# Starting credits on the layer-1 hand-back semaphores, and the guard on reloading the layer-1 context

A Trainium2 kernel in raw Bass, reviewed for correctness before it was run.

## The reference

~~~python
import numpy as np
import jax
import jax.numpy as jnp
def _softmax(x, axis=-1):
    return jax.nn.softmax(x, axis=axis)
def _gelu(x):
    return jax.nn.gelu(x, approximate=True)
def _silu(x):
    return jax.nn.silu(x)
def _sigmoid(x):
    return jax.nn.sigmoid(x)
def _layernorm(x, axis=-1, eps=1e-05):
    m = jnp.mean(x, axis=axis, keepdims=True)
    v = jnp.var(x, axis=axis, keepdims=True)
    return (x - m) / jnp.sqrt(v + eps)
def _scatter_add(tgt, idx, src, axis=0):
    return tgt.at[idx].add(src)
def _segment_sum(src, seg, n):
    return jax.ops.segment_sum(src, seg, n)
kernel_name = 'mk_xattn_seq_d2_seqx_r8_5adaed'
def setup_inputs(seed: int=0):
    np.random.seed(seed)
    _w = jnp.asarray
    def _rec_inputs():
        import jax
        import jax.numpy as jnp
        _rk = jax.random.key(seed)
        x = -1.394e-06 + 0.9999 * jax.random.normal(jax.random.fold_in(_rk, 1), (4, 256, 128), jnp.float32)
        _lenS = 256 - jax.random.randint(jax.random.fold_in(_rk, 7), (4,), 0, max(1, 256 // 4) + 1, jnp.int32)
        _lenS2 = 512 - jax.random.randint(jax.random.fold_in(_rk, 8), (4,), 0, max(1, 512 // 4) + 1, jnp.int32)
        _ctx_1024P = jax.random.normal(jax.random.fold_in(_rk, 11), (4, 16, 128), jnp.float32)
        _ctx_1024c = jax.random.dirichlet(jax.random.fold_in(_rk, 511), 0.3 * jnp.ones((16,), jnp.float32), (4, 512))
        _ctx_1024t = jnp.einsum('bsk,bkd->bsd', _ctx_1024c, _ctx_1024P)
        _ctx_1024t = _ctx_1024t * jax.lax.rsqrt(jnp.mean(jnp.square(_ctx_1024t)) + 1e-12) * 0.953939
        ctx_1024 = 0.000241658 + 0.999772 * (_ctx_1024t + 0.3 * jax.random.normal(jax.random.fold_in(_rk, 611), (4, 512, 128), jnp.float32))
        return (x, ctx_1024)
    x, ctx_1024 = _rec_inputs()
    def _L0_xattn_setup():
        import jax, jax.numpy as jnp
        import numpy as np
        D = 128
        H = 16
        DF = 4 * D
        LQ, LKV, B = (256, 512, 2)
        EPS = 1e-05
        def _ln(x, g, b):
            mu = jnp.mean(x, axis=-1, keepdims=True)
            var = jnp.mean(jnp.square(x - mu), axis=-1, keepdims=True)
            return (x - mu) * jax.lax.rsqrt(var + EPS) * g + b
        def _mha(q, k, v, wq, wk, wv, wo):
            q = q @ wq.T
            k = k @ wk.T
            v = v @ wv.T
            b, lq, _ = q.shape
            lv = v.shape[1]
            qh = q.reshape(b, lq, H, -1).transpose(0, 2, 1, 3)
            kh = k.reshape(b, lv, H, -1).transpose(0, 2, 1, 3)
            vh = v.reshape(b, lv, H, -1).transpose(0, 2, 1, 3)
            dh = qh.shape[-1]
            scores = jnp.einsum('bhqd,bhkd->bhqk', qh, kh) / jnp.sqrt(jnp.float32(dh))
            attn = jax.nn.softmax(scores, axis=-1)
            o = jnp.einsum('bhqk,bhkd->bhqd', attn, vh)
            o = o.transpose(0, 2, 1, 3).reshape(b, lq, -1)
            return o @ wo.T
        key = jax.random.key(seed)
        kid = [0]
        def nrm(shape, s=1.0):
            kid[0] += 1
            return jax.random.normal(jax.random.fold_in(key, kid[0]), shape, dtype=jnp.float32) * s
        inp = {'q': nrm((B, LQ, D)), 'k': nrm((B, LKV, D)), 'v': nrm((B, LKV, D)), 'sa_wq': nrm((D, D), 0.02), 'sa_wk': nrm((D, D), 0.02), 'sa_wv': nrm((D, D), 0.02), 'sa_wo': nrm((D, D), 0.02), 'ca_wq': nrm((D, D), 0.02), 'ca_wk': nrm((D, D), 0.02), 'ca_wv': nrm((D, D), 0.02), 'ca_wo': nrm((D, D), 0.02), 'g_sa': jnp.ones((D,), jnp.float32), 'b_sa': jnp.zeros((D,), jnp.float32), 'g_qca': jnp.ones((D,), jnp.float32), 'b_qca': jnp.zeros((D,), jnp.float32), 'g_kca': jnp.ones((D,), jnp.float32), 'b_kca': jnp.zeros((D,), jnp.float32), 'g_vca': jnp.ones((D,), jnp.float32), 'b_vca': jnp.zeros((D,), jnp.float32), 'g_out': jnp.ones((D,), jnp.float32), 'b_out': jnp.zeros((D,), jnp.float32), 'ffn_w1': nrm((DF, D), 0.02), 'ffn_b1': jnp.zeros((DF,), jnp.float32), 'ffn_w2': nrm((D, DF), 0.02), 'ffn_b2': jnp.zeros((D,), jnp.float32)}
        return inp
    _L0_xattn_all = _L0_xattn_setup()
    _L0_xattn_in = {k: v for k, v in _L0_xattn_all.items() if k in ('sa_wq', 'sa_wk', 'sa_wv', 'sa_wo', 'ca_wq', 'ca_wk', 'ca_wv', 'ca_wo', 'g_sa', 'b_sa', 'g_qca', 'b_qca', 'g_kca', 'b_kca', 'g_vca', 'b_vca', 'g_out', 'b_out', 'ffn_w1', 'ffn_b1', 'ffn_w2', 'ffn_b2')}
    del _L0_xattn_all
    def _L1_xattn_setup():
        import jax, jax.numpy as jnp
        import numpy as np
        MODEL_DIM = 128
        HEAD_SIZE = 64
        N_HEADS = MODEL_DIM // HEAD_SIZE
        HIDDEN = 4 * MODEL_DIM
        B, S = (4, 256)
        def _mha(x, ctx, wq, wk, wv, wo):
            b, s, d = x.shape
            t = ctx.shape[1]
            q = (x @ wq).reshape(b, s, N_HEADS, HEAD_SIZE)
            k = (ctx @ wk).reshape(b, t, N_HEADS, HEAD_SIZE)
            v = (ctx @ wv).reshape(b, t, N_HEADS, HEAD_SIZE)
            scores = jnp.einsum('bqhd,bkhd->bhqk', q, k) / jnp.sqrt(jnp.float32(HEAD_SIZE)).astype(x.dtype)
            attn = jax.nn.softmax(scores, axis=-1)
            out = jnp.einsum('bhqk,bkhd->bqhd', attn, v).reshape(b, s, d)
            return out @ wo
        def _swiglu(x, wg, wu, wd):
            return jax.nn.silu(x @ wg) * (x @ wu) @ wd
        key = jax.random.key(seed)
        ks = jax.random.split(key, 20)
        sc = 0.02
        d, h = (MODEL_DIM, HIDDEN)
        return {'x': jax.random.normal(ks[0], (B, S, d), dtype=jnp.float32), 'y': jax.random.normal(ks[1], (B, S, d), dtype=jnp.float32), 'sa_wq': jax.random.normal(ks[2], (d, d), dtype=jnp.float32) * sc, 'sa_wk': jax.random.normal(ks[3], (d, d), dtype=jnp.float32) * sc, 'sa_wv': jax.random.normal(ks[4], (d, d), dtype=jnp.float32) * sc, 'sa_wo': jax.random.normal(ks[5], (d, d), dtype=jnp.float32) * sc, 'samlp_wg': jax.random.normal(ks[6], (d, h), dtype=jnp.float32) * sc, 'samlp_wu': jax.random.normal(ks[7], (d, h), dtype=jnp.float32) * sc, 'samlp_wd': jax.random.normal(ks[8], (h, d), dtype=jnp.float32) * sc, 'ca_wq': jax.random.normal(ks[9], (d, d), dtype=jnp.float32) * sc, 'ca_wk': jax.random.normal(ks[10], (d, d), dtype=jnp.float32) * sc, 'ca_wv': jax.random.normal(ks[11], (d, d), dtype=jnp.float32) * sc, 'ca_wo': jax.random.normal(ks[12], (d, d), dtype=jnp.float32) * sc, 'camlp_wg': jax.random.normal(ks[13], (d, h), dtype=jnp.float32) * sc, 'camlp_wu': jax.random.normal(ks[14], (d, h), dtype=jnp.float32) * sc, 'camlp_wd': jax.random.normal(ks[15], (h, d), dtype=jnp.float32) * sc}
    _L1_xattn_all = _L1_xattn_setup()
    _L1_xattn_in = {k: v for k, v in _L1_xattn_all.items() if k in ('sa_wq', 'sa_wk', 'sa_wv', 'sa_wo', 'samlp_wg', 'samlp_wu', 'samlp_wd', 'ca_wq', 'ca_wk', 'ca_wv', 'ca_wo', 'camlp_wg', 'camlp_wu', 'camlp_wd')}
    del _L1_xattn_all
    return {'x': x, 'ctx_1024': ctx_1024, 'L0_xattn_sa_wq': _L0_xattn_in['sa_wq'], 'L0_xattn_sa_wk': _L0_xattn_in['sa_wk'], 'L0_xattn_sa_wv': _L0_xattn_in['sa_wv'], 'L0_xattn_sa_wo': _L0_xattn_in['sa_wo'], 'L0_xattn_ca_wq': _L0_xattn_in['ca_wq'], 'L0_xattn_ca_wk': _L0_xattn_in['ca_wk'], 'L0_xattn_ca_wv': _L0_xattn_in['ca_wv'], 'L0_xattn_ca_wo': _L0_xattn_in['ca_wo'], 'L0_xattn_g_sa': _L0_xattn_in['g_sa'], 'L0_xattn_b_sa': _L0_xattn_in['b_sa'], 'L0_xattn_g_qca': _L0_xattn_in['g_qca'], 'L0_xattn_b_qca': _L0_xattn_in['b_qca'], 'L0_xattn_g_kca': _L0_xattn_in['g_kca'], 'L0_xattn_b_kca': _L0_xattn_in['b_kca'], 'L0_xattn_g_vca': _L0_xattn_in['g_vca'], 'L0_xattn_b_vca': _L0_xattn_in['b_vca'], 'L0_xattn_g_out': _L0_xattn_in['g_out'], 'L0_xattn_b_out': _L0_xattn_in['b_out'], 'L0_xattn_ffn_w1': _L0_xattn_in['ffn_w1'], 'L0_xattn_ffn_b1': _L0_xattn_in['ffn_b1'], 'L0_xattn_ffn_w2': _L0_xattn_in['ffn_w2'], 'L0_xattn_ffn_b2': _L0_xattn_in['ffn_b2'], 'L1_xattn_sa_wq': _L1_xattn_in['sa_wq'], 'L1_xattn_sa_wk': _L1_xattn_in['sa_wk'], 'L1_xattn_sa_wv': _L1_xattn_in['sa_wv'], 'L1_xattn_sa_wo': _L1_xattn_in['sa_wo'], 'L1_xattn_samlp_wg': _L1_xattn_in['samlp_wg'], 'L1_xattn_samlp_wu': _L1_xattn_in['samlp_wu'], 'L1_xattn_samlp_wd': _L1_xattn_in['samlp_wd'], 'L1_xattn_ca_wq': _L1_xattn_in['ca_wq'], 'L1_xattn_ca_wk': _L1_xattn_in['ca_wk'], 'L1_xattn_ca_wv': _L1_xattn_in['ca_wv'], 'L1_xattn_ca_wo': _L1_xattn_in['ca_wo'], 'L1_xattn_camlp_wg': _L1_xattn_in['camlp_wg'], 'L1_xattn_camlp_wu': _L1_xattn_in['camlp_wu'], 'L1_xattn_camlp_wd': _L1_xattn_in['camlp_wd']}
def reference(x, ctx_1024, L0_xattn_sa_wq, L0_xattn_sa_wk, L0_xattn_sa_wv, L0_xattn_sa_wo, L0_xattn_ca_wq, L0_xattn_ca_wk, L0_xattn_ca_wv, L0_xattn_ca_wo, L0_xattn_g_sa, L0_xattn_b_sa, L0_xattn_g_qca, L0_xattn_b_qca, L0_xattn_g_kca, L0_xattn_b_kca, L0_xattn_g_vca, L0_xattn_b_vca, L0_xattn_g_out, L0_xattn_b_out, L0_xattn_ffn_w1, L0_xattn_ffn_b1, L0_xattn_ffn_w2, L0_xattn_ffn_b2, L1_xattn_sa_wq, L1_xattn_sa_wk, L1_xattn_sa_wv, L1_xattn_sa_wo, L1_xattn_samlp_wg, L1_xattn_samlp_wu, L1_xattn_samlp_wd, L1_xattn_ca_wq, L1_xattn_ca_wk, L1_xattn_ca_wv, L1_xattn_ca_wo, L1_xattn_camlp_wg, L1_xattn_camlp_wu, L1_xattn_camlp_wd):
    import jax
    import jax.numpy as jnp
    def _L0_xattn_ref(q, k, v, sa_wq, sa_wk, sa_wv, sa_wo, ca_wq, ca_wk, ca_wv, ca_wo, g_sa, b_sa, g_qca, b_qca, g_kca, b_kca, g_vca, b_vca, g_out, b_out, ffn_w1, ffn_b1, ffn_w2, ffn_b2):
        import jax, jax.numpy as jnp
        import numpy as np
        D = 128
        H = 16
        DF = 4 * D
        LQ, LKV, B = (256, 512, 2)
        EPS = 1e-05
        def _ln(x, g, b):
            mu = jnp.mean(x, axis=-1, keepdims=True)
            var = jnp.mean(jnp.square(x - mu), axis=-1, keepdims=True)
            return (x - mu) * jax.lax.rsqrt(var + EPS) * g + b
        def _mha(q, k, v, wq, wk, wv, wo):
            q = q @ wq.T
            k = k @ wk.T
            v = v @ wv.T
            b, lq, _ = q.shape
            lv = v.shape[1]
            qh = q.reshape(b, lq, H, -1).transpose(0, 2, 1, 3)
            kh = k.reshape(b, lv, H, -1).transpose(0, 2, 1, 3)
            vh = v.reshape(b, lv, H, -1).transpose(0, 2, 1, 3)
            dh = qh.shape[-1]
            scores = jnp.einsum('bhqd,bhkd->bhqk', qh, kh) / jnp.sqrt(jnp.float32(dh))
            attn = jax.nn.softmax(scores, axis=-1)
            o = jnp.einsum('bhqk,bhkd->bhqd', attn, vh)
            o = o.transpose(0, 2, 1, 3).reshape(b, lq, -1)
            return o @ wo.T
        q = _ln(q, g_sa, b_sa)
        q = q + _mha(q, q, q, sa_wq, sa_wk, sa_wv, sa_wo)
        q = _ln(q, g_qca, b_qca)
        k = _ln(k, g_kca, b_kca)
        v = _ln(v, g_vca, b_vca)
        q = q[..., :D] + _mha(q, k, v, ca_wq, ca_wk, ca_wv, ca_wo)
        h = _ln(q, g_out, b_out)
        h = jax.nn.relu(h @ ffn_w1.T + ffn_b1) @ ffn_w2.T + ffn_b2
        return q + h
    def _L1_xattn_ref(x, y, sa_wq, sa_wk, sa_wv, sa_wo, samlp_wg, samlp_wu, samlp_wd, ca_wq, ca_wk, ca_wv, ca_wo, camlp_wg, camlp_wu, camlp_wd):
        import jax, jax.numpy as jnp
        import numpy as np
        MODEL_DIM = 128
        HEAD_SIZE = 64
        N_HEADS = MODEL_DIM // HEAD_SIZE
        HIDDEN = 4 * MODEL_DIM
        B, S = (4, 256)
        def _mha(x, ctx, wq, wk, wv, wo):
            b, s, d = x.shape
            t = ctx.shape[1]
            q = (x @ wq).reshape(b, s, N_HEADS, HEAD_SIZE)
            k = (ctx @ wk).reshape(b, t, N_HEADS, HEAD_SIZE)
            v = (ctx @ wv).reshape(b, t, N_HEADS, HEAD_SIZE)
            scores = jnp.einsum('bqhd,bkhd->bhqk', q, k) / jnp.sqrt(jnp.float32(HEAD_SIZE)).astype(x.dtype)
            attn = jax.nn.softmax(scores, axis=-1)
            out = jnp.einsum('bhqk,bkhd->bqhd', attn, v).reshape(b, s, d)
            return out @ wo
        def _swiglu(x, wg, wu, wd):
            return jax.nn.silu(x @ wg) * (x @ wu) @ wd
        x = x + _mha(x, x, sa_wq, sa_wk, sa_wv, sa_wo)
        x = x + _swiglu(x, samlp_wg, samlp_wu, samlp_wd)
        x = x + _mha(x, y, ca_wq, ca_wk, ca_wv, ca_wo)
        x = x + _swiglu(x, camlp_wg, camlp_wu, camlp_wd)
        return x
    x = _L0_xattn_ref(x, ctx_1024, ctx_1024, L0_xattn_sa_wq, L0_xattn_sa_wk, L0_xattn_sa_wv, L0_xattn_sa_wo, L0_xattn_ca_wq, L0_xattn_ca_wk, L0_xattn_ca_wv, L0_xattn_ca_wo, L0_xattn_g_sa, L0_xattn_b_sa, L0_xattn_g_qca, L0_xattn_b_qca, L0_xattn_g_kca, L0_xattn_b_kca, L0_xattn_g_vca, L0_xattn_b_vca, L0_xattn_g_out, L0_xattn_b_out, L0_xattn_ffn_w1, L0_xattn_ffn_b1, L0_xattn_ffn_w2, L0_xattn_ffn_b2)
    x = _L1_xattn_ref(x, ctx_1024, L1_xattn_sa_wq, L1_xattn_sa_wk, L1_xattn_sa_wv, L1_xattn_sa_wo, L1_xattn_samlp_wg, L1_xattn_samlp_wu, L1_xattn_samlp_wd, L1_xattn_ca_wq, L1_xattn_ca_wk, L1_xattn_ca_wv, L1_xattn_ca_wo, L1_xattn_camlp_wg, L1_xattn_camlp_wu, L1_xattn_camlp_wd)
    return x
_drawn_inputs = setup_inputs
def setup_inputs(seed=0):
    import zlib
    import numpy as np
    out = dict(_drawn_inputs(seed))
    spreads = {'L0_xattn_g_sa': (1.0, 0.2),
     'L0_xattn_b_sa': (0.0, 0.1),
     'L0_xattn_g_qca': (1.0, 0.2),
     'L0_xattn_b_qca': (0.0, 0.1),
     'L0_xattn_g_kca': (1.0, 0.6),
     'L0_xattn_b_kca': (0.0, 2.0),
     'L0_xattn_g_vca': (1.0, 0.6),
     'L0_xattn_b_vca': (0.0, 0.8),
     'L0_xattn_g_out': (1.0, 0.6),
     'L0_xattn_b_out': (0.0, 0.8),
     'L0_xattn_ffn_b1': (0.0, 0.291),
     'L0_xattn_ffn_b2': (0.0, 0.1)}
    factors = {'L0_xattn_sa_wq': 8.0,
     'L0_xattn_sa_wk': 8.0,
     'L0_xattn_sa_wv': 8.0,
     'L0_xattn_sa_wo': 8.0,
     'L0_xattn_ca_wq': 8.0,
     'L0_xattn_ca_wk': 8.0,
     'L1_xattn_sa_wq': 8.0,
     'L1_xattn_sa_wk': 8.0,
     'L1_xattn_sa_wv': 6.063,
     'L1_xattn_sa_wo': 6.711,
     'L1_xattn_samlp_wg': 4.601,
     'L1_xattn_samlp_wu': 4.603,
     'L1_xattn_samlp_wd': 4.562,
     'L1_xattn_ca_wq': 32.32,
     'L1_xattn_ca_wk': 32.34,
     'L1_xattn_camlp_wg': 4.523,
     'L1_xattn_camlp_wu': 4.459,
     'L1_xattn_camlp_wd': 4.46,
     'L1_xattn_ca_wv': 3.733,
     'L1_xattn_ca_wo': 3.777}
    for name, (base, spread) in spreads.items():
        noise = np.random.default_rng([zlib.crc32(name.encode()), seed]).standard_normal(out[name].shape)
        drawn = base * np.exp(spread * noise) if base else spread * noise
        out[name] = jnp.asarray(drawn.astype(out[name].dtype))
    for name, factor in factors.items():
        out[name] = (out[name] * factor).astype(out[name].dtype)
    return out
~~~

## The kernel before

This version passed the check below.

Parts that the change does not touch are left out, as marked.

~~~python
import concourse.bass as bass
from concourse import mybir
from contextlib import ExitStack
B, TQ, TC, D = 4, 256, 512, 128
H0, DH0 = 16, 8
H1, DH1 = 2, 64
DF = 4 * D
EPS = 1e-5
P = 128
QT = TQ // P
GROUP = 4
GROUPS = H0 // GROUP
PAIRS = H0 // 2
PRODUCTS = 6
STACK = PRODUCTS * 2 * DH0
ROWS = STACK + 6
Q_PART = (0, 0, 0, 1, 1, 2)
K_PART = (0, 1, 2, 0, 1, 0)
SLAB_ORDER = (0, 1, 3, 2, 4, 5)
V_WIDTH = 32
T_KEYS = {"self": TQ, "cross": TC}
TILES = {u: GROUP * QT * T_KEYS[u] // 512 for u in T_KEYS}
WEIGHTS = (
# ... lines 24 to 34 left out
W_TILES = _n
W_FIRST = W_AT["self_wo"]
W_LAYER1 = W_AT["b_self_wq"]
VECTORS = ("g_in", "b_in", "g_k", "b_k", "g_v", "b_v", "g_mid", "b_mid", "g_out", "b_out", "b2", "b1")
V_AT = {n: i for i, n in enumerate(VECTORS)}
C_CENTRE, C_MEAN, C_IDENT, C_ONES, C_VEC = 0, P, 2 * P, 3 * P, 3 * P + 2
C_WIDTH = C_VEC + len(VECTORS) - 1 + DF // P
# ... lines 42 to 48 left out
    + [("att_turn", "self"), ("att_norm", "self"), ("att_back", "self"), ("att_wo", "self")]
    + [("ln_centre", "mid"), ("ln_var", "mid"), ("ln_apply", "mid"), ("q_proj", "cross")]
    + attention_steps("cross")
    + [("att_turn", "cross"), ("att_norm", "cross"), ("att_back", "cross"), ("att_wo", "cross")]
    + [("ln_centre", "out"), ("ln_var", "out"), ("ln_apply", "out")]
    + [("ffn_up", 0), ("ffn_up", 1), ("ffn_down",)]
)
def layer1_half(u):
    n = QT * H1 * T_KEYS[u] // 512
    return (
        [("b_k", u), ("b_v", u), ("b_q", u)]
        + [("b_score", u, t) for t in range(n)]
        + [("b_norm", u, t) for t in range(n)]
        + [("b_turn", u, t) for t in range(n)]
        + [("b_pv", u), ("b_wo", u)]
        + [("b_mlp", u, 0), ("b_mlp", u, 1), ("b_down", u)]
    )
LAYER1 = [("b_load",)] + layer1_half("self") + layer1_half("cross") + [("b_store",)]
def weight(step):
    kind = step[0]
    if kind == "att":
        return 7
    if kind in ("load", "b_load", "b_store", "att_norm"):
        return 0
    if kind in ("b_mlp",):
        return 17
    if kind in ("b_down", "ffn_up", "ffn_down"):
        return 17
    if kind in ("b_score",):
        return 9
    return 8
def merged():
    total0, total1 = sum(map(weight, LAYER0)), sum(map(weight, LAYER1))
    out, n, done0, done1 = [], 0, 0, 0
    for step in LAYER0:
        while n < len(LAYER1) and done1 * total0 <= done0 * total1:
            out.append((1, LAYER1[n]))
            done1 += weight(LAYER1[n])
            n += 1
        out.append((0, step))
        done0 += weight(step)
    return out + [(1, s) for s in LAYER1[n:]]
MERGED = merged()
class Signal:
    def __init__(self, sem, per, first=0, own=None):
        self.sem, self.per, self.first, self.own = sem, per, first, per if own is None else own
    def at(self, i, k):
        return i * self.per + (self.first + k)
    def before(self, i):
        return i * self.per + (self.first + self.own - self.per)
def two_layers(nc, x_t, ctx_t, w_all, c_all, out_t):
    fp32, bf16, u32 = mybir.dt.float32, mybir.dt.bfloat16, mybir.dt.uint32
    ALU = mybir.AluOpType
    ACT = mybir.ActivationFunctionType
    AX = mybir.AxisListType.X
    ctx = ExitStack()
    with ctx:
        def sb(name, shape, dt=fp32):
            return ctx.enter_context(nc.sbuf_tensor(name, shape, dt))
        def signal(name, per):
            return Signal(ctx.enter_context(nc.semaphore(name)), per)
        def shared(name, **own):
            sem, first, stages = ctx.enter_context(nc.semaphore(name)), 0, {}
            for stage, n in own.items():
                stages[stage] = Signal(sem, sum(own.values()), first, n)
                first += n
            return stages
        W = sb("weights", [P, W_TILES, P])
        C = sb("constants", [P, C_WIDTH])
        ident16 = sb("ident16", [P, P], bf16)
        eps = sb("eps", [P, 1])
        zeros = sb("zeros", [P, QT, GROUP])
        x_in = sb("x_in", [P, TQ])
        c_in = sb("c_in", [P, TC])
        LN_N = {"in": TQ, "ctx": TC, "mid": TQ, "out": TQ}
        square = {n: sb(f"square_{n}", [P, LN_N[n]]) for n in LN_N}
        logvar = {n: sb(f"logvar_{n}", [P, LN_N[n]]) for n in LN_N}
        rstd = {n: sb(f"rstd_{n}", [P, LN_N[n]]) for n in LN_N}
        unit = {n: sb(f"unit_{n}", [P, LN_N[n]]) for n in LN_N}
        normed = {n: sb(f"normed_{n}", [P, TQ]) for n in ("in", "mid", "out")}
        k_in = sb("k_in", [P, TC])
        v_in = sb("v_in", [P, TC])
        q_part = {u: [sb(f"q_part_{u}{j}", [P, TQ], bf16) for j in range(3)] for u in T_KEYS}
        k_part = {u: [sb(f"k_part_{u}{j}", [P, T_KEYS[u]], bf16) for j in range(3)] for u in T_KEYS}
        q_rest = {u: sb(f"q_rest_{u}", [P, TQ]) for u in T_KEYS}
        k_rest = {u: sb(f"k_rest_{u}", [P, T_KEYS[u]]) for u in T_KEYS}
        q_stack = {u: sb(f"q_stack_{u}", [P, PAIRS, TQ], bf16) for u in T_KEYS}
        k_stack = {u: sb(f"k_stack_{u}", [P, PAIRS, 2, T_KEYS[u]], bf16) for u in T_KEYS}
        v_ones = {u: sb(f"v_ones_{u}", [P, T_KEYS[u] // P, H0, V_WIDTH]) for u in T_KEYS}
        neg_max = sb("neg_max", [P, 2, QT, GROUP])
        neg_rest = sb("neg_rest", [P, 2, QT, GROUP])
        neg_part = sb("neg_part", [P, 2, QT, GROUP, 3], bf16)
        probs_t = sb("probs_t", [P, 2, GROUP, TC // P, TQ])
        heads_t = sb("heads_t", [P, GROUPS, TQ])
        recip = sb("recip", [P, QT, H0])
        heads = sb("heads", [P, QT, H0, DH0])
        heads_f = sb("heads_f", [P, TQ])
        attended = {u: sb(f"attended_{u}", [P, TQ]) for u in T_KEYS}
        hidden = sb("hidden", [P, DF // P, TQ])
        x_mid = sb("x_mid", [P, TQ])
        ctx1 = sb("ctx1", [P, TC])
        bq = sb("bq", [P, TQ])
        bk = sb("bk", [P, TC])
        bv = sb("bv", [P, TC // P, P])
        b_neg = sb("b_neg", [P, H1, QT])
        b_sum = sb("b_sum", [P, H1, QT])
        b_rec = sb("b_rec", [P, H1, QT])
        b_probs = sb("b_probs", [P, H1, QT, TC])
        b_probs_t = sb("b_probs_t", [P, H1, TC // P, TQ])
# ... lines 158 to 163 left out
        ps = ctx.enter_context(nc.psum_tensor("ps", [P, 8, 512], fp32))
# ... lines 165 to 171 left out
        def by_norm(name, ctx_own=1):
            return {"ctx": signal(f"{name}_ctx", ctx_own), **shared(name, **{"in": 1, "mid": 1, "out": 1})}
        US = ("self", "cross")
        const_loaded = signal("const_loaded", 0)
        w_first_loaded = signal("w_first_loaded", 0)
        w_rest_loaded = signal("w_rest_loaded", 0)
        w_layer1_loaded = signal("w_layer1_loaded", 0)
        stacks_clear = signal("stacks_clear", 0)
        stacks_set = signal("stacks_set", 0)
        ones_set = signal("ones_set", 0)
        eps_set = signal("eps_set", 0)
        zeros_set = signal("zeros_set", 0)
        v_clear = signal("v_clear", 0)
        x_loaded = signal("x_loaded", 16)
        c_loaded = signal("c_loaded", 16)
        centred = by_norm("centred")
        squared = by_norm("squared")
# ... lines 189 to 191 left out
        scaled = by_norm("scaled")
        affine = by_norm("affine", 2)
        q_made = shared("q_made", self=1, cross=1)
        k_made = shared("k_made", self=1, cross=1)
        v_made = shared("v_made", self=1, cross=1)
        q_first = shared("q_first", self=1, cross=1)
        k_first = shared("k_first", self=1, cross=1)
        q_less = shared("q_less", self=1, cross=1)
        k_less = shared("k_less", self=1, cross=1)
        q_split = shared("q_split", self=2, cross=2)
        k_split = shared("k_split", self=2, cross=2)
        v_kept = shared("v_kept", self=1, cross=1)
        q_stacked = shared("q_stacked", self=16 * PRODUCTS, cross=16 * PRODUCTS)
        k_stacked = {u: signal(f"k_stacked_{u}", 32 * PRODUCTS) for u in US}
        scores = shared("scores", self=TILES["self"] * GROUPS, cross=TILES["cross"] * GROUPS)
        maxed = shared("maxed", self=TILES["self"] * GROUPS, cross=TILES["cross"] * GROUPS)
        neg_1 = shared("neg_1", self=GROUPS, cross=GROUPS)
        neg_2 = shared("neg_2", self=GROUPS, cross=GROUPS)
        neg_3 = shared("neg_3", self=GROUPS, cross=GROUPS)
        neg_split = shared("neg_split", self=GROUPS, cross=GROUPS)
        neg_turned = shared("neg_turned", self=GROUPS, cross=GROUPS)
        neg_placed = shared("neg_placed", self=GROUPS, cross=GROUPS)
        scores_t = shared("scores_t", self=TILES["self"] * GROUPS, cross=TILES["cross"] * GROUPS)
        exped = shared("exped", self=TILES["self"] * GROUPS, cross=TILES["cross"] * GROUPS)
        weighted = shared("weighted", self=GROUPS, cross=GROUPS)
        heads_kept = shared("heads_kept", self=GROUPS, cross=GROUPS)
        heads_turned = shared("heads_turned", self=QT, cross=QT)
        inverted = shared("inverted", self=QT, cross=QT)
        divided = shared("divided", self=QT, cross=QT)
        heads_back = shared("heads_back", self=1, cross=1)
        heads_done = shared("heads_done", self=1, cross=1)
        projected = shared("projected", self=1, cross=1)
        residual = shared("residual", self=1, cross=1)
        ffn_made = signal("ffn_made", 2)
        ffn_kept = signal("ffn_kept", DF // P)
        ffn_summed = signal("ffn_summed", 1)
        layer0_done = signal("layer0_done", 1)
        ctx1_loaded = signal("ctx1_loaded", 16)
        N1 = {u: QT * H1 * T_KEYS[u] // 512 for u in US}
        b_q_made = shared("b_q_made", self=1, cross=1)
        b_k_made = shared("b_k_made", self=1, cross=1)
        b_v_made = shared("b_v_made", self=1, cross=1)
        b_q_kept = shared("b_q_kept", self=1, cross=1)
        b_k_kept = shared("b_k_kept", self=1, cross=1)
        b_v_kept = shared("b_v_kept", self=1, cross=1)
        b_scores = shared("b_scores", self=N1["self"], cross=N1["cross"])
        b_maxed = shared("b_maxed", self=N1["self"], cross=N1["cross"])
        b_exped = shared("b_exped", self=H1 * QT, cross=H1 * QT)
        b_inverted = shared("b_inverted", self=H1, cross=H1)
        b_normed = shared("b_normed", self=H1 * QT, cross=H1 * QT)
        b_turned = shared("b_turned", self=N1["self"], cross=N1["cross"])
        b_turned_kept = shared("b_turned_kept", self=N1["self"], cross=N1["cross"])
        b_weighted = shared("b_weighted", self=1, cross=1)
        b_heads_kept = shared("b_heads_kept", self=1, cross=1)
        b_projected = shared("b_projected", self=1, cross=1)
        b_residual = shared("b_residual", self=1, cross=1)
        b_gate_made = shared("b_gate_made", self=2, cross=2)
        b_up_made = shared("b_up_made", self=2, cross=2)
        b_gate_exp = shared("b_gate_exp", self=2, cross=2)
        b_gate_one = shared("b_gate_one", self=2, cross=2)
        b_gate_inv = shared("b_gate_inv", self=2, cross=2)
        b_gate_silu = shared("b_gate_silu", self=2, cross=2)
        b_hidden_kept = shared("b_hidden_kept", self=2, cross=2)
        b_down_made = shared("b_down_made", self=1, cross=1)
        b_done = shared("b_done", self=1, cross=1)
        stored = signal("stored", 16)
        LN_SRC = {"in": (x_in, x_loaded, 16), "ctx": (c_in, c_loaded, 16),
                  "mid": (attended["self"], residual["self"], 1), "out": (attended["cross"], residual["cross"], 1)}
        def ln_banks(n):
            if n == "ctx":
                return ps[:, 0, :], ps[:, 1, :]
            return ps[:, 5, 0:TQ], ps[:, 5, TQ:2 * TQ]
        Q_SRC = {"self": (normed["in"], affine["in"]), "cross": (normed["mid"], affine["mid"])}
        K_SRC = {"self": (normed["in"], affine["in"]), "cross": (k_in, affine["ctx"])}
        V_SRC = {"self": (normed["in"], affine["in"]), "cross": (v_in, affine["ctx"])}
        def q_bank(u):
            return ps[:, 2, 0:TQ]
        def k_bank(u):
            return ps[:, 3, 0:TQ] if u == "self" else ps[:, 0, :]
        def v_bank(u):
            return ps[:, 4, 0:TQ] if u == "self" else ps[:, 1, :]
        def b_k_bank(u):
            return ps[:, 6, 0:T_KEYS[u]]
        def b_v_bank(u):
            return ps[:, 7, 0:T_KEYS[u]].rearrange("p (t f) -> p t f", f=P)
        def b_q_bank(u):
            return ps[:, 6, TQ:2 * TQ] if u == "self" else ps[:, 6, 0:TQ]
        def b_tile(u, t):
            return [(t, qt) for qt in range(QT)] if u == "self" else [(t // QT, t % QT)]
        def b_score_bank(u, t, qt):
            return ps[:, 6 + t % 2, qt * TQ:(qt + 1) * TQ] if u == "self" else ps[:, 6 + t % 2, :]
        def reuse(eng, sig, i):
            if not (isinstance(i, int) and i == 0):
                eng.wait_ge(sig.sem, sig.before(i))
        def run(eng, steps):
            for kind, *args in LAYER0:
                if kind in steps:
                    steps[kind](0, *args)
            with eng.Fori(1, B) as b:
                for layer, (kind, *args) in MERGED:
                    if kind in steps:
                        steps[kind](b - 1 if layer else b, *args)
            for kind, *args in LAYER1:
                if kind in steps:
                    steps[kind](B - 1, *args)
        block = ctx.enter_context(nc.Block())
        @block.sync
        def _(sp):
            sp.dma_start(C[:, :], c_all).then_inc(const_loaded.sem, 16)
            def load(i):
                reuse(sp, centred["in"], i)
                sp.dma_start(x_in[:, :], x_t[:, bass.ds(i * TQ, TQ)]).then_inc(x_loaded.sem, 16)
                reuse(sp, centred["ctx"], i)
                sp.dma_start(c_in[:, :], ctx_t[:, bass.ds(i * TC, TC)]).then_inc(c_loaded.sem, 16)
                if isinstance(i, int):
                    w_view = w_all.rearrange("p (t n) -> p t n", n=P)
                    sp.dma_start(W[:, 0:W_FIRST, :], w_view[:, 0:W_FIRST, :]).then_inc(w_first_loaded.sem, 16)
                    sp.dma_start(W[:, W_FIRST:W_LAYER1, :], w_view[:, W_FIRST:W_LAYER1, :]).then_inc(w_rest_loaded.sem, 16)
                    sp.dma_start(W[:, W_LAYER1:, :], w_view[:, W_LAYER1:, :]).then_inc(w_layer1_loaded.sem, 16)
                    sp.wait_ge(stacks_clear.sem, 2)
            def part_ready(first, split, i, part):
                if part == 0:
                    sp.wait_ge(first.sem, first.at(i, 1))
                else:
                    sp.wait_ge(split.sem, split.at(i, part))
            def q_proj(i, u):
                for n in SLAB_ORDER:
                    part_ready(q_first[u], q_split[u], i, Q_PART[n])
                    sp.dma_start(q_stack[u][16 * n:16 * n + 16, :, :], q_part[u][Q_PART[n]][:, :])\
                        .then_inc(q_stacked[u].sem, 16)
            def k_proj(i, u):
                for n in (0, 3, 5, 1, 4, 2):
                    part_ready(k_first[u], k_split[u], i, K_PART[n])
                    for hh in range(2):
                        at = 16 * n + DH0 * hh
                        sp.dma_start(k_stack[u][at:at + DH0, :, hh, :],
                                     k_part[u][K_PART[n]][64 * hh:64 * hh + 64, :]).then_inc(k_stacked[u].sem, 16)
            def b_load(i):
                reuse(sp, b_k_made["cross"], i)
                reuse(sp, b_v_made["cross"], i)
                sp.dma_start(ctx1[:, :], ctx_t[:, bass.ds(i * TC, TC)]).then_inc(ctx1_loaded.sem, 16)
            def b_store(i):
                sp.wait_ge(b_done["cross"].sem, b_done["cross"].at(i, 1))
                sp.dma_start(out_t[:, bass.ds(i * TQ, TQ)], b_out["cross"][:, :]).then_inc(stored.sem, 16)
            run(sp, dict(load=load, q_proj=q_proj, k_proj=k_proj, b_load=b_load, b_store=b_store))
            sp.wait_ge(stored.sem, 16 * B)
        @block.gpsimd
        def _(pool):
            nc.gpsimd.memset(k_stack["cross"][:].rearrange("p a b t -> p (a b t)").bitcast(u32), 0)\
                .then_inc(stacks_clear.sem, 1)
            nc.gpsimd.memset(zeros[:, :, :], 0.0).then_inc(zeros_set.sem, 1)
            pool.wait_ge(zeros_set.sem, 1)
            def att(i, u, s, p):
                g = s + 1
                if p or not 0 <= g < GROUPS:
                    return
                slot = g % 2
                neg, rest, part = neg_max[:, slot], neg_rest[:, slot], neg_part[:, slot]
                pool.wait_ge(maxed[u].sem, maxed[u].at(i, TILES[u] * (g + 1)))
                if g >= 2:
                    pool.wait_ge(neg_turned[u].sem, neg_turned[u].at(i, g - 1))
                nc.gpsimd.tensor_tensor(part[:, :, :, 0], neg, zeros[:, :, :], ALU.add).then_inc(neg_1[u].sem, 1)
                pool.wait_ge(neg_1[u].sem, neg_1[u].at(i, g + 1))
                nc.gpsimd.tensor_tensor(rest, neg, part[:, :, :, 0], ALU.subtract).then_inc(neg_2[u].sem, 1)
                pool.wait_ge(neg_2[u].sem, neg_2[u].at(i, g + 1))
                nc.gpsimd.tensor_tensor(part[:, :, :, 1], rest, zeros[:, :, :], ALU.add).then_inc(neg_3[u].sem, 1)
                pool.wait_ge(neg_3[u].sem, neg_3[u].at(i, g + 1))
                nc.gpsimd.tensor_tensor(part[:, :, :, 2], rest, part[:, :, :, 1], ALU.subtract)\
                    .then_inc(neg_split[u].sem, 1)
            run(pool, dict(att=att))
        @block.scalar
        def _(act):
            act.wait_ge(const_loaded.sem, 16)
            act.wait_ge(eps_set.sem, 1)
            def ln_centre(i, n):
                act.wait_ge(centred[n].sem, centred[n].at(i, 1))
                nc.scalar.activation(square[n][:, :], ln_banks(n)[0], ACT.Square).then_inc(squared[n].sem, 1)
            def ln_var(i, n):
                act.wait_ge(variance[n].sem, variance[n].at(i, 1))
                nc.scalar.activation(logvar[n][:, :], ln_banks(n)[1], ACT.Ln, bias=eps[:, :]).then_inc(logged[n].sem, 1)
                act.wait_ge(logged[n].sem, logged[n].at(i, 1))
                nc.scalar.activation(rstd[n][:, :], logvar[n][:, :], ACT.Exp, scale=-0.5).then_inc(rooted[n].sem, 1)
            def q_proj(i, u):
                act.wait_ge(q_made[u].sem, q_made[u].at(i, 1))
                nc.scalar.copy(q_part[u][0][:, :], q_bank(u)).then_inc(q_first[u].sem, 1)
            def k_proj(i, u):
                act.wait_ge(k_made[u].sem, k_made[u].at(i, 1))
                nc.scalar.copy(k_part[u][0][:, :], k_bank(u)).then_inc(k_first[u].sem, 1)
            def v_proj(i, u):
                act.wait_ge(v_made[u].sem, v_made[u].at(i, 1))
# ... lines 382 to 397 left out
                per_head = T_KEYS[u] // 256
                kt = 2 * (p % per_head)
                nc.scalar.activation(probs_t[:, s % 2, p // per_head, kt:kt + 2, :],
                                     ps[:, 2 + n % 2, :].rearrange("p (t q) -> p t q", t=2),
                                     ACT.Exp, scale=DH0 ** -0.5).then_inc(exped[u].sem, 1)
            def att_turn(i, u):
                keep_heads(i, u, GROUPS - 1)
            def att_back(i, u):
                act.wait_ge(heads_back[u].sem, heads_back[u].at(i, 1))
                nc.scalar.copy(heads_f[:, :], ps[:, 5, 0:TQ]).then_inc(heads_done[u].sem, 1)
            def ffn_up(i, m):
                act.wait_ge(ffn_made.sem, ffn_made.at(i, m + 1))
                for t in range(2):
                    nc.scalar.activation(hidden[:, 2 * m + t, :], ps[:, m, t * TQ:(t + 1) * TQ], ACT.Relu,
                                         bias=vec("b1", 2 * m + t)).then_inc(ffn_kept.sem, 1)
            def b_q(i, u):
                act.wait_ge(b_q_made[u].sem, b_q_made[u].at(i, 1))
                nc.scalar.mul(bq[:, :], b_q_bank(u), DH1 ** -0.5).then_inc(b_q_kept[u].sem, 1)
            def b_k(i, u):
                act.wait_ge(b_k_made[u].sem, b_k_made[u].at(i, 1))
                nc.scalar.copy(bk[:, 0:T_KEYS[u]], b_k_bank(u)).then_inc(b_k_kept[u].sem, 1)
            def b_score(i, u, t):
                act.wait_ge(b_maxed[u].sem, b_maxed[u].at(i, t + 1))
                for h, qt in b_tile(u, t):
                    nc.scalar.activation(b_probs[:, h, qt, 0:T_KEYS[u]], b_score_bank(u, t, qt), ACT.Exp,
                                         bias=b_neg[:, h, qt:qt + 1], accum_out=b_sum[:, h, qt:qt + 1])\
                        .then_inc(b_exped[u].sem, 1)
            def b_turn(i, u, m):
                act.wait_ge(b_turned[u].sem, b_turned[u].at(i, m + 1))
                per_head = T_KEYS[u] // 256
                kt = 2 * (m % per_head)
                nc.scalar.copy(b_probs_t[:, m // per_head, kt:kt + 2, :],
                               ps[:, 6 + m % 2, :].rearrange("p (t q) -> p t q", t=2)).then_inc(b_turned_kept[u].sem, 1)
            def b_pv(i, u):
                act.wait_ge(b_weighted[u].sem, b_weighted[u].at(i, 1))
                nc.scalar.copy(b_heads[:, :], ps[:, 6, 0:TQ]).then_inc(b_heads_kept[u].sem, 1)
            def b_mlp(i, u, m):
                act.wait_ge(b_gate_made[u].sem, b_gate_made[u].at(i, m + 1))
                nc.scalar.activation(b_exp[:, m, :], ps[:, 6, :], ACT.Exp, scale=-1.0).then_inc(b_gate_exp[u].sem, 1)
            run(act, dict(ln_centre=ln_centre, ln_var=ln_var, q_proj=q_proj, k_proj=k_proj, v_proj=v_proj,
                          att=att, att_turn=att_turn, att_back=att_back, ffn_up=ffn_up, b_q=b_q, b_k=b_k,
                          b_score=b_score, b_turn=b_turn, b_pv=b_pv, b_mlp=b_mlp))
        @block.vector
        def _(dve):
            dve.wait_ge(const_loaded.sem, 16)
            nc.vector.tensor_copy(ident16[:, :], ident).then_inc(stacks_set.sem, 1)
            nc.vector.memset(eps[:, :], EPS).then_inc(eps_set.sem, 1)
            for u in US:
                nc.vector.memset(v_ones[u][:], 0.0).then_inc(v_clear.sem, 1)
            nc.vector.memset(k_stack["self"][:].rearrange("p a b t -> p (a b t)").bitcast(u32), 0)\
                .then_inc(stacks_clear.sem, 1)
            dve.wait_ge(v_clear.sem, 2)
            for u in US:
                last = nc.vector.memset(v_ones[u][:, :, :, DH0:DH0 + 1], 1.0)
            last.then_inc(stacks_set.sem, 1)
            dve.wait_ge(stacks_clear.sem, 2)
            for u in US:
                for hh in range(2):
                    rows = k_stack[u][STACK:ROWS, :, hh, :]
                    nc.vector.tensor_scalar(rows, rows, C[STACK:ROWS, C_ONES + hh:C_ONES + hh + 1], None, ALU.add)\
                        .then_inc(ones_set.sem, 1)
            def ln_apply(i, n):
                dve.wait_ge(rooted[n].sem, rooted[n].at(i, 1))
                nc.vector.tensor_tensor(unit[n][:, :], ln_banks(n)[0], rstd[n][:, :], ALU.mult).then_inc(scaled[n].sem, 1)
                dve.wait_ge(scaled[n].sem, scaled[n].at(i, 1))
                outs = (("k", k_in), ("v", v_in)) if n == "ctx" else ((n, normed[n]),)
                for name, out in outs:
                    nc.vector.tensor_scalar(out[:, :], unit[n][:, :], vec(f"g_{name}"), vec(f"b_{name}"),
                                            ALU.mult, ALU.add).then_inc(affine[n].sem, 1)
            def split(i, bank, parts, rest, first, less, done):
                dve.wait_ge(first.sem, first.at(i, 1))
                nc.vector.tensor_tensor(rest[:, :], bank, parts[0][:, :], ALU.subtract).then_inc(less.sem, 1)
                dve.wait_ge(less.sem, less.at(i, 1))
                nc.vector.tensor_copy(parts[1][:, :], rest[:, :]).then_inc(done.sem, 1)
                dve.wait_ge(done.sem, done.at(i, 1))
                nc.vector.tensor_tensor(parts[2][:, :], rest[:, :], parts[1][:, :], ALU.subtract).then_inc(done.sem, 1)
            def q_proj(i, u):
                split(i, q_bank(u), q_part[u], q_rest[u], q_first[u], q_less[u], q_split[u])
            def k_proj(i, u):
                split(i, k_bank(u), k_part[u], k_rest[u], k_first[u], k_less[u], k_split[u])
            def place(i, u, g):
                dve.wait_ge(neg_turned[u].sem, neg_turned[u].at(i, g + 1))
                nc.vector.tensor_copy(q_stack[u][STACK:ROWS, 2 * g:2 * g + 2, :],
                                      neg_rows[STACK:ROWS, 0:2 * TQ].rearrange("p (a q) -> p a q", a=2))\
                    .then_inc(neg_placed[u].sem, 1)
            def att(i, u, s, p):
                if p == TILES[u] // 2 + 1 and 0 <= s + 1 < GROUPS:
                    place(i, u, s + 1)
                g = s + 2
# ... lines 487 to 489 left out
                if p == 0 and g >= 2:
                    dve.wait_ge(neg_split[u].sem, neg_split[u].at(i, g - 1))
                dve.wait_ge(scores[u].sem, scores[u].at(i, n + 1))
                if u == "self":
                    out, src = neg_max[:, g % 2, :, p], ps[:, n % 2, :].rearrange("p (a k) -> p a k", a=QT)
# ... lines 495 to 497 left out
            def att_norm(i, u):
                for qt in range(QT):
                    turned = ps[:, 2 + qt, :].rearrange("p (h c) -> p h c", c=V_WIDTH)
                    dve.wait_ge(heads_turned[u].sem, heads_turned[u].at(i, qt + 1))
                    nc.vector.reciprocal(recip[:, qt, :], turned[:, :, DH0]).then_inc(inverted[u].sem, 1)
                    dve.wait_ge(inverted[u].sem, inverted[u].at(i, qt + 1))
                    nc.vector.tensor_tensor(heads[:, qt, :, :], turned[:, :, 0:DH0],
                                            recip[:, qt, :].unsqueeze(2).to_broadcast([P, H0, DH0]), ALU.mult)\
                        .then_inc(divided[u].sem, 1)
            def att_wo(i, u):
                before = normed["in" if u == "self" else "mid"]
                dve.wait_ge(projected[u].sem, projected[u].at(i, 1))
                nc.vector.tensor_tensor(attended[u][:, :], ps[:, 4, 0:TQ], before[:, :], ALU.add)\
                    .then_inc(residual[u].sem, 1)
            def ffn_down(i):
                reuse(dve, b_residual["self"], i)
                dve.wait_ge(ffn_summed.sem, ffn_summed.at(i, 1))
                nc.vector.scalar_tensor_tensor(x_mid[:, :], ps[:, 2, 0:TQ], vec("b2"), attended["cross"][:, :],
                                               ALU.add, ALU.add).then_inc(layer0_done.sem, 1)
            def b_v(i, u):
                dve.wait_ge(b_v_made[u].sem, b_v_made[u].at(i, 1))
                nc.vector.tensor_copy(bv[:, 0:T_KEYS[u] // P, :], b_v_bank(u)).then_inc(b_v_kept[u].sem, 1)
            def b_score(i, u, t):
                dve.wait_ge(b_scores[u].sem, b_scores[u].at(i, t + 1))
                if u == "self":
                    out, src = b_neg[:, t, :], ps[:, 6 + t % 2, :].rearrange("p (a k) -> p a k", a=QT)
# ... lines 524 to 526 left out
            def b_norm(i, u, t):
                for h, qt in b_tile(u, t):
                    if qt == 0:
                        dve.wait_ge(b_exped[u].sem, b_exped[u].at(i, QT * (h + 1)))
                        nc.vector.reciprocal(b_rec[:, h, :], b_sum[:, h, :]).then_inc(b_inverted[u].sem, 1)
                        dve.wait_ge(b_inverted[u].sem, b_inverted[u].at(i, h + 1))
                    rows = b_probs[:, h, qt, 0:T_KEYS[u]]
                    nc.vector.tensor_scalar(rows, rows, b_rec[:, h, qt:qt + 1], None, ALU.mult)\
                        .then_inc(b_normed[u].sem, 1)
            def b_wo(i, u):
                before = x_mid if u == "self" else b_out["self"]
                dve.wait_ge(b_projected[u].sem, b_projected[u].at(i, 1))
                nc.vector.tensor_tensor(b_attended[u][:, :], ps[:, 7, 0:TQ], before[:, :], ALU.add)\
                    .then_inc(b_residual[u].sem, 1)
            def b_mlp(i, u, m):
                dve.wait_ge(b_gate_exp[u].sem, b_gate_exp[u].at(i, m + 1))
                nc.vector.tensor_scalar(b_gate[:, m, :], b_exp[:, m, :], 1.0, None, ALU.add).then_inc(b_gate_one[u].sem, 1)
                dve.wait_ge(b_gate_one[u].sem, b_gate_one[u].at(i, m + 1))
                nc.vector.reciprocal(b_exp[:, m, :], b_gate[:, m, :]).then_inc(b_gate_inv[u].sem, 1)
                dve.wait_ge(b_gate_inv[u].sem, b_gate_inv[u].at(i, m + 1))
                nc.vector.tensor_tensor(b_gate[:, m, :], ps[:, 6, :], b_exp[:, m, :], ALU.mult)\
                    .then_inc(b_gate_silu[u].sem, 1)
                dve.wait_ge(b_gate_silu[u].sem, b_gate_silu[u].at(i, m + 1))
                dve.wait_ge(b_up_made[u].sem, b_up_made[u].at(i, m + 1))
                nc.vector.tensor_tensor(b_hidden[:, 2 * m:2 * m + 2, :],
                                        ps[:, 7, :].rearrange("p (t q) -> p t q", t=2),
                                        b_gate[:, m, :].rearrange("p (t q) -> p t q", t=2), ALU.mult)\
                    .then_inc(b_hidden_kept[u].sem, 1)
            def b_down(i, u):
                dve.wait_ge(b_down_made[u].sem, b_down_made[u].at(i, 1))
                if u == "cross":
                    reuse(dve, stored, i)
                nc.vector.tensor_tensor(b_out[u][:, :], ps[:, 6, 0:TQ], b_attended[u][:, :], ALU.add)\
                    .then_inc(b_done[u].sem, 1)
            run(dve, dict(ln_apply=ln_apply, q_proj=q_proj, k_proj=k_proj, att=att, att_norm=att_norm,
                          att_wo=att_wo, ffn_down=ffn_down, b_v=b_v, b_score=b_score, b_norm=b_norm,
                          b_wo=b_wo, b_mlp=b_mlp, b_down=b_down))
        @block.tensor
        def _(pe):
            mm = nc.tensor.matmul
            def ln_centre(i, n):
                src, ready, k = LN_SRC[n]
                if n == "in":
                    reuse(pe, layer0_done, i)
                    if isinstance(i, int):
                        pe.wait_ge(const_loaded.sem, 16)
# ... lines 573 to 696 left out
            def b_source(u):
                return (x_mid, layer0_done) if u == "self" else (b_out["self"], b_done["self"])
            def b_k(i, u):
                if u == "self":
                    if isinstance(i, int):
                        pe.wait_ge(layer0_done.sem, layer0_done.at(i, 1))
                    else:
                        pe.wait_ge(layer0_done.sem, layer0_done.at(i, 1))
                        pe.wait_ge(w_layer1_loaded.sem, 16)
                    reuse(pe, b_done["cross"], i)
                    src = x_mid
                else:
                    pe.wait_ge(ctx1_loaded.sem, ctx1_loaded.at(i, 16))
                    pe.wait_ge(b_done["self"].sem, b_done["self"].at(i, 1))
                    src = ctx1
                mm(b_k_bank(u), w(f"b_{u}_wk"), src[:, :], start=True, stop=True).then_inc(b_k_made[u].sem, 1)
            def b_v(i, u):
                src = x_mid if u == "self" else ctx1
                for t in range(T_KEYS[u] // P):
                    last = mm(b_v_bank(u)[:, t, :], src[:, t * P:(t + 1) * P], w(f"b_{u}_wv"), start=True, stop=True)
                last.then_inc(b_v_made[u].sem, 1)
            def b_q(i, u):
                src, ready = b_source(u)
# ... lines 720 to 722 left out
            def b_score(i, u, t):
                if t == 0:
                    pe.wait_ge(b_q_kept[u].sem, b_q_kept[u].at(i, 1))
                elif t == 1:
                    pe.wait_ge(b_v_kept[u].sem, b_v_kept[u].at(i, 1))
                else:
                    pe.wait_ge(b_exped[u].sem, b_exped[u].at(i, t - 1))
# ... lines 730 to 788 left out
def kernel(**inputs):
# ... lines 790 to 822 left out
    args = [nc.dram_tensor(n, v.shape, fp32, kind="ExternalInput").ap() for n, v in arrays.items()]
    out = nc.dram_tensor("out_t", (D, B * TQ), fp32, kind="ExternalOutput").ap()
# ... lines 825 to 828 left out
~~~

## The change

The buffer-recycling waits of layer 1 run with a loop register, so on the first trip they asked for a count of zero. The change gives `b_v_kept`, `b_done` and `stored` a starting credit, posted once by the engine that owns each semaphore, and puts that credit into `Signal.at` and `Signal.before`. First-trip waits are then met by a real increment. The reload of `ctx1` also drops from two waits on the tensor engine to one wait on the vector engine's copy of V.

~~~diff
--- before.py
+++ after.py
@@ -89,14 +89,15 @@
         done0 += weight(step)
     return out + [(1, s) for s in LAYER1[n:]]
 MERGED = merged()
 class Signal:
-    def __init__(self, sem, per, first=0, own=None):
+    def __init__(self, sem, per, first=0, own=None, credit=0):
         self.sem, self.per, self.first, self.own = sem, per, first, per if own is None else own
+        self.credit = credit
     def at(self, i, k):
-        return i * self.per + (self.first + k)
+        return i * self.per + (self.credit + self.first + k)
     def before(self, i):
-        return i * self.per + (self.first + self.own - self.per)
+        return i * self.per + (self.credit + self.first + self.own - self.per)
 def two_layers(nc, x_t, ctx_t, w_all, c_all, out_t):
     fp32, bf16, u32 = mybir.dt.float32, mybir.dt.bfloat16, mybir.dt.uint32
     ALU = mybir.AluOpType
     ACT = mybir.ActivationFunctionType
@@ -106,12 +107,12 @@
         def sb(name, shape, dt=fp32):
             return ctx.enter_context(nc.sbuf_tensor(name, shape, dt))
         def signal(name, per):
             return Signal(ctx.enter_context(nc.semaphore(name)), per)
-        def shared(name, **own):
+        def shared(name, credit=0, **own):
             sem, first, stages = ctx.enter_context(nc.semaphore(name)), 0, {}
             for stage, n in own.items():
-                stages[stage] = Signal(sem, sum(own.values()), first, n)
+                stages[stage] = Signal(sem, sum(own.values()), first, n, credit)
                 first += n
             return stages
         W = sb("weights", [P, W_TILES, P])
         C = sb("constants", [P, C_WIDTH])
@@ -232,9 +233,9 @@
         b_k_made = shared("b_k_made", self=1, cross=1)
         b_v_made = shared("b_v_made", self=1, cross=1)
         b_q_kept = shared("b_q_kept", self=1, cross=1)
         b_k_kept = shared("b_k_kept", self=1, cross=1)
-        b_v_kept = shared("b_v_kept", self=1, cross=1)
+        b_v_kept = shared("b_v_kept", credit=1, self=1, cross=1)
         b_scores = shared("b_scores", self=N1["self"], cross=N1["cross"])
         b_maxed = shared("b_maxed", self=N1["self"], cross=N1["cross"])
         b_exped = shared("b_exped", self=H1 * QT, cross=H1 * QT)
         b_inverted = shared("b_inverted", self=H1, cross=H1)
@@ -252,10 +253,10 @@
         b_gate_inv = shared("b_gate_inv", self=2, cross=2)
         b_gate_silu = shared("b_gate_silu", self=2, cross=2)
         b_hidden_kept = shared("b_hidden_kept", self=2, cross=2)
         b_down_made = shared("b_down_made", self=1, cross=1)
-        b_done = shared("b_done", self=1, cross=1)
-        stored = signal("stored", 16)
+        b_done = shared("b_done", credit=1, self=1, cross=1)
+        stored = shared("stored", credit=16, store=16)["store"]
         LN_SRC = {"in": (x_in, x_loaded, 16), "ctx": (c_in, c_loaded, 16),
                   "mid": (attended["self"], residual["self"], 1), "out": (attended["cross"], residual["cross"], 1)}
         def ln_banks(n):
             if n == "ctx":
@@ -297,8 +298,9 @@
         block = ctx.enter_context(nc.Block())
         @block.sync
         def _(sp):
             sp.dma_start(C[:, :], c_all).then_inc(const_loaded.sem, 16)
+            sp.sem_inc(stored.sem, stored.credit)
             def load(i):
                 reuse(sp, centred["in"], i)
                 sp.dma_start(x_in[:, :], x_t[:, bass.ds(i * TQ, TQ)]).then_inc(x_loaded.sem, 16)
                 reuse(sp, centred["ctx"], i)
@@ -326,16 +328,15 @@
                         at = 16 * n + DH0 * hh
                         sp.dma_start(k_stack[u][at:at + DH0, :, hh, :],
                                      k_part[u][K_PART[n]][64 * hh:64 * hh + 64, :]).then_inc(k_stacked[u].sem, 16)
             def b_load(i):
-                reuse(sp, b_k_made["cross"], i)
-                reuse(sp, b_v_made["cross"], i)
+                reuse(sp, b_v_kept["cross"], i)
                 sp.dma_start(ctx1[:, :], ctx_t[:, bass.ds(i * TC, TC)]).then_inc(ctx1_loaded.sem, 16)
             def b_store(i):
                 sp.wait_ge(b_done["cross"].sem, b_done["cross"].at(i, 1))
                 sp.dma_start(out_t[:, bass.ds(i * TQ, TQ)], b_out["cross"][:, :]).then_inc(stored.sem, 16)
             run(sp, dict(load=load, q_proj=q_proj, k_proj=k_proj, b_load=b_load, b_store=b_store))
-            sp.wait_ge(stored.sem, 16 * B)
+            sp.wait_ge(stored.sem, stored.at(B - 1, 16))
         @block.gpsimd
         def _(pool):
             nc.gpsimd.memset(k_stack["cross"][:].rearrange("p a b t -> p (a b t)").bitcast(u32), 0)\
                 .then_inc(stacks_clear.sem, 1)
@@ -438,8 +439,10 @@
                           att=att, att_turn=att_turn, att_back=att_back, ffn_up=ffn_up, b_q=b_q, b_k=b_k,
                           b_score=b_score, b_turn=b_turn, b_pv=b_pv, b_mlp=b_mlp))
         @block.vector
         def _(dve):
+            for credited in (b_v_kept["self"], b_done["self"]):
+                dve.sem_inc(credited.sem, credited.credit)
             dve.wait_ge(const_loaded.sem, 16)
             nc.vector.tensor_copy(ident16[:, :], ident).then_inc(stacks_set.sem, 1)
             nc.vector.memset(eps[:, :], EPS).then_inc(eps_set.sem, 1)
             for u in US:
~~~

## The check

The check is the build for the chip, then a run in the instruction-level simulator with its race detector on. The run must end, and the outputs must be finite and agree with the reference within bounds. The ways it can end:

A. it passes
B. a data race: two accesses to the same memory (SBUF, PSUM or DRAM) that nothing orders, a PSUM bank conflict among them
C. a semaphore race: a wait that different increments can meet, or an increment or clear that is not ordered with a wait and can change what the wait sees
D. deadlock or hang: instructions wait on each other for ever, whether the build finds the cycle, the simulator stops, or the run times out
E. NaN or inf turns up in an output or on the way
F. wrong values: finite, but they differ from the reference by more than the check allows
G. a read of memory that was never written or still holds another tile's data, or an access out of bounds
H. the build refuses the kernel: no space, an operand or instruction that the hardware rules do not allow, or a check of the builder such as low-precision accumulation
I. the chip stops the program with an error

## The review, before the run

**Arithmetic of the credited signals.** Layer 1 runs trips 0 to 2 inside `Fori(1, B)` with `i = b - 1`, then trip 3 with a Python integer. `reuse` skips only a Python zero, so the loop's trip 0 does wait.

- `b_v_kept` has per 2 and credit 1.
  - `before(i)` for cross is 2i+1, so the values are 1, 3, 5, 7. The count is 1 + 2i after i full trips, an exact match.
  - `at(i, 1)` is 2i+2 for self and 2i+3 for cross. The final count is 9.
- `b_done` has the same shape.
  - The tensor engine's `reuse(pe, b_done["cross"], i)` waits for 2i+1. The credit alone meets it on trip 0.
  - `b_store` waits for 2i+3, which is credit + 2i + self + cross.
- `stored` has per 16 and credit 16.
  - `b_down` cross waits for 16i+16, which is the credit plus i stores.
  - The last wait, `stored.at(B - 1, 16)`, is 48+16+16 = 80, equal to 16 + 4·16.

Every use of these signals that is shown goes through `at` or `before`. The only raw count, `16 * B`, was replaced. `b_source` passes the `Signal` object itself. A raw number in the omitted tensor code would be off by one, but the file's style makes that unlikely.

**Are the credits posted, and once?** `sp.sem_inc(stored.sem, stored.credit)` and the `dve.sem_inc` loop both stand before `run`, outside the loop. The DVE loop takes only the self entry of each shared pair, so each semaphore gets one credit, not two. They precede every wait on their own engine, so no wait can hold one back.

**Can another increment meet a credited wait?**
- `b_v_kept` and `b_done` are raised only from the vector queue. The credit is first in program order and the later increments follow in order.
- `b_load(0)` waits for 1, and the credit is what first makes the count 1. `b_load(1)` waits for 3. The self copy of trip 1 may come early, but it follows the cross copy of trip 0 on the same engine.
- `stored` mixes a sequencer increment with DMA increments. The credit precedes every store on SP. Store i waits for `b_done["cross"]`, which the vector engine posts only after its own `stored` wait of trip i. Credit, wait, store and next wait therefore form one chain, and two stores are never in flight together.

**`ctx1` reuse.** The writer is the DMA in `b_load(i)`. The readers are the `b_k` and `b_v` cross matmuls of trip i-1.
- The new wait sees the vector copy, which waited on `b_v_made["cross"]`, posted by the last of four matmuls. The `b_k` matmul is earlier in the tensor queue. The Trainium skill's "TensorE: Matmul & The Clock Gate" says matmuls start and complete in program order.
- The old code already relied on this, with one increment for four V matmuls.
- Independently, SP has passed `b_store(i-1)` before `b_load(i)`, and that waited on the whole trip.

**Deadlock.** The cross V copy of trip i-1 needs only the `ctx1` load of trip i-1 and earlier work. Nothing it needs stands behind `b_load(i)` on SP. The first-trip waits need only credits posted unconditionally.

**`b_out["cross"]` and `b_out["self"]`.** The vector write waits for all earlier stores, and the store waits for `b_done`. This is the same protection as before, shifted by the credit.

**Rest.** `shared(name, credit=0, **own)` does not collide with any stage name. The number of semaphores is unchanged. Tiles, banks, shapes, dtypes and arithmetic are untouched, so there is no new NaN, bounds or numeric risk.

**Least trusted place.** It is `sp.sem_inc(stored.sem, stored.credit)`. The skill's "DMA: Bandwidth & Descriptors" advises dedicating a semaphore to DMA and having it at 0 at first DMA use, and here it holds 16. The waits remain multiples of 16 and the sum is exact, so only a strict builder or detector rule about mixed sources would object. That `sem_inc` accepts an amount is also taken from its use here.

Chances: A 82%, B 2%, C 6%, D 3%, E 0.5%, F 1%, G 0.5%, H 4%, I 1%.

Forecast: A

## The result

The version passed the check.

## Which parts matter

Each of these was run through the same check:

- the change without its part at lines 337 to 442 (from `sp.wait_ge(stored.sem, 16 * B)`) of the kernel before: deadlocked ("DeadlockException: Deadlock detected! / simulate(): machine quiescent with 12 timeline(s) still parked — deadlock: /   core 0 I-1228: parked on SemWait { wait: SyncWait { sync_type: semaphore, id: 165, ant_name: Some("b_v_made"), wait_mode: sem_ge_reg, wait_value: None, wait_reg: Some("DVE_tmp_1225") }, receive_overhead_ns: 7 }")

## Why

**Thresholds and credits moved together.** `Signal.at` and `Signal.before` now add `self.credit`, so every wait built from a credited signal rises by that amount. One post per semaphore has to match it.

- `b_v_kept` and `b_done` carry credit 1. The vector engine posts each once, through `for credited in (b_v_kept["self"], b_done["self"]):`.
- `stored` carries credit 16. SP posts it with `sp.sem_inc(stored.sem, stored.credit)`.
- All three posts stand before `run`, so they run once, and ahead of every wait on their engine, so no wait there can hold them back.

**The run with a part left out.** That version lacked the vector loop and kept the old last wait. It kept the raised thresholds and deadlocked. The message shows the vector engine parked on `b_v_made` with a register wait.

In layer-1 order, the tensor engine does `b_k` self, then `b_v` self. The vector engine does `b_v` self, and only later `b_down`, the step that raises `b_done`. On the loop's first trip `i = b - 1` is a register holding 0. `reuse` does not skip it, and `reuse(pe, b_done["cross"], i)` asks for 1.

Without the credit `b_done` is 0, so by the code the tensor engine stops in `b_k` self. The vector engine waits in `b_v` self for matmuls behind that stop. Its own `b_down`, which would raise `b_done`, lies behind its wait.

SP's `b_load` on that trip also asks `b_v_kept` for 1, which without the credit only the blocked vector copy could supply. The message prints one of twelve parked timelines, so the other ends of this cycle are read from the code.

**Counts with the credits in place.** Over four trips:
- `b_load(i)` waits for 2i+1, which is the credit plus two copies per earlier trip.
- `b_k` self waits for 2i+1 on `b_done`. Trip i's own `b_done` increments come after that wait, so they cannot meet it early.
- `b_down` cross waits for 16i+16 on `stored`, which is the credit plus i stores.
- The last wait is 48 + 16 + 16 = 80.

**`ctx1` reuse.** The single wait on `b_v_kept["cross"]` stands for both old ones. The vector copy waits for `b_v_made["cross"]`, raised by the last V matmul, and `b_k` cross is earlier on the tensor queue. SP has also passed `b_store(i - 1)` before `b_load(i)` of the next trip.

**Slips that would have broken it (not run).**
- Posting for both entries of `b_done` would give it credit 2. The `b_store` wait, 2i+3, would then be met after `b_down` self alone, and the store could read `b_out["cross"]` too early.
- Leaving out SP's credit would stop the vector engine in the first `b_down` cross at 16, ahead of the store that needs its `b_done`.
- Keeping `16 * B` with the rest in place would let the last wait pass at 64, after three stores.

**Not settled.** The left-out part joins the vector credits and the last wait, so the run says nothing of the last wait alone. No run isolates the `b_load` change or SP's credit.

## On a chip

The Trainium skill's "DMA: Bandwidth & Descriptors" says that a DMA semaphore should be dedicated and must be 0 at its first DMA use, while `stored` is also raised by `sp.sem_inc` and already holds 16 when the first store is issued. The waits stay at full multiples of 16 and the code never has two stores in flight, but nothing shown tests that start on a chip.

## The review in hindsight

The forecast was right. The deciding step was to write each wait as a number per trip, for example "the values are 1, 3, 5, 7" for `b_load`, and to match it with the credit plus the increments of earlier trips.

The second deciding step was noticing that `reuse` "skips only a Python zero, so the loop's trip 0 does wait". The run with the vector credits left out bears this out: without them the program deadlocks. The statement "The credit alone meets it on trip 0", made of the wait in `b_k`, names the dependency that, by the code, closes that cycle.

The place it trusted least, the SP increment on a semaphore that DMAs also raise, was accepted by the build and the race detector. That also settles its doubt whether `sem_inc` takes an amount. It was a fair doubt to keep, because the skill page says the semaphore must be 0 at first DMA use, and no chip run is shown. No real flaw shows.

## What to carry to other kernels

When a change adds a starting credit to a semaphore's wait thresholds, find the one post that supplies it and check that it runs once, outside the loop and ahead of every wait on its engine. In the run without the vector credits, raised thresholds with no post behind them deadlocked. Where DMAs raise the semaphore, check the credit also against the skill page's statement that it must be 0 at first DMA use; here the build and the race detector accepted a start of 16 on `stored`, which SP's DMAs raise. Write each first-trip and last-trip wait as a number, and look for raw counts that bypass the helper. Check whether the guard that skips the first wait also applies when the trip index is a loop register.
